# A change to a kernel

A Trainium2 kernel in raw Bass. Each change is traced through the code before it is run; then its result is given, and at the end why.

## The inputs

From the reference program:

~~~python
kernel_name = 'mk_gnn_resnorm_d1_gnn_r8_6ab0a4'
_drawn_inputs = setup_inputs
def setup_inputs(seed: int=0):
    np.random.seed(seed)
    _w = jnp.asarray
    def _rec_inputs():
        import jax
        import jax.numpy as jnp
        _gk = jax.random.key(seed)
        x = -0.0005121 + 1.001 * jax.random.normal(jax.random.fold_in(_gk, 1), (6250, 64), jnp.float32)
        src = jax.random.randint(jax.random.fold_in(_gk, 2), (200000,), 0, 6250, jnp.int32)
        dst = jax.random.randint(jax.random.fold_in(_gk, 3), (200000,), 0, 6250, jnp.int32)
        _o = jnp.argsort(dst, stable=True)
        src = src[_o]
        dst = dst[_o]
        return (x, src, dst)
    x, src, dst = _rec_inputs()
    def _L0_gnn_setup():
        import jax, jax.numpy as jnp
        import numpy as np
        N_NODES = 6250
        N_EDGES = 100000
        IN_CH = 64
        HID = 128
        OUT_CH = 64
        BN_EPS = 1e-05
        key = jax.random.key(seed)
        k = jax.random.split(key, 6)
        x = jax.random.normal(k[0], (N_NODES, IN_CH), dtype=jnp.float32)
        edge_index = jax.random.randint(k[1], (2, N_EDGES), 0, N_NODES, dtype=jnp.int64)
        gamma = jnp.ones((IN_CH,), dtype=jnp.float32)
        beta = jnp.zeros((IN_CH,), dtype=jnp.float32)
        W1 = jax.random.normal(k[2], (2 * IN_CH, HID), dtype=jnp.float32) * 0.05
        b1 = jnp.zeros((HID,), dtype=jnp.float32)
        W2 = jax.random.normal(k[3], (HID, OUT_CH), dtype=jnp.float32) * 0.05
        b2 = jnp.zeros((OUT_CH,), dtype=jnp.float32)
        return {'x': x, 'edge_index': edge_index, 'gamma': gamma, 'beta': beta, 'W1': W1, 'b1': b1, 'W2': W2, 'b2': b2}
    _L0_gnn_all = _L0_gnn_setup()
    _L0_gnn_in = {k: v for k, v in _L0_gnn_all.items() if k in ('gamma', 'beta', 'W1', 'b1', 'W2', 'b2')}
    del _L0_gnn_all
    return {'x': x, 'src': src, 'dst': dst, 'L0_gnn_gamma': _L0_gnn_in['gamma'], 'L0_gnn_beta': _L0_gnn_in['beta'], 'L0_gnn_W1': _L0_gnn_in['W1'], 'L0_gnn_b1': _L0_gnn_in['b1'], 'L0_gnn_W2': _L0_gnn_in['W2'], 'L0_gnn_b2': _L0_gnn_in['b2']}
def setup_inputs(seed=0):
    import zlib
    import numpy as np
    out = dict(_drawn_inputs(seed))
    spreads = {'L0_gnn_gamma': (1.0, 0.2),
     'L0_gnn_beta': (0.0, 0.504),
     'L0_gnn_b1': (0.0, 0.1),
     'L0_gnn_b2': (0.0, 0.1)}
    factors = {}
    for name, (base, spread) in spreads.items():
        noise = np.random.default_rng([zlib.crc32(name.encode()), seed]).standard_normal(out[name].shape)
        drawn = base * np.exp(spread * noise) if base else spread * noise
        out[name] = jnp.asarray(drawn.astype(out[name].dtype))
    for name, factor in factors.items():
        out[name] = (out[name] * factor).astype(out[name].dtype)
    return out
~~~

## The kernel

This version passes the check below. Parts that the changes do not touch are left out, as marked.

~~~python
import concourse.bass as bass
import concourse.mybir as mybir
import numpy as np
from contextlib import ExitStack
def edge_conv_program(nc, x, src, dst, gamma, beta, W1, b1, W2, b2, out):
    f32, i32, bf16 = mybir.dt.float32, mybir.dt.int32, mybir.dt.bfloat16
    ALU, ACT, AX = mybir.AluOpType, mybir.ActivationFunctionType, mybir.AxisListType
    P = 128
    N, C = x.shape
    E = src.shape[0]
    HID = W1.shape[1]
    C1 = C + 1
    TG = 4
    GE = TG * P
    WI = 2
    WE = WI * GE
    SL = 42
    NPC = 3
    SR = SL * NPC
    WB = 7
    NI = -(-E // (2 * WE)) * WI
    NW = -(-(NI // WI) // WB) * WB
    NI = NW * WI
    S = NW * WE
    BASE = (0, E - S)
    TILES = S // P
    SB = 112
    NB = TILES // SB
    PN, TN = P, -(-N // P)
    LR = N - (PN - 1) * TN
    XG = -(-TN // TG)
    TH = -(-TN // 2)
    AG = -(-TH // TG)
    AU = 2 * AG - (TN % 2 if TH % TG == 1 else 0)
    AS = 4
    NOH = 14
    AHEAD = 5
    PICKED = 26
    REST = 8
    NX = 12
    NS = 4
    LB = NW - WB
    GROUPS = [(w, w + WB) for w in range(0, LB, WB)] + [(LB, NW - 2), (NW - 2, NW)]
    ROWS = 64 + SL
    SCALE = -(2.0 ** 112)
    EPS = 1e-5
    FAR = 1.0e6
    GT = -(-E // P)
    ND = 8
    assert C == 64 and HID == P and S <= E < 2 * S and TILES == NB * SB and 0 < LR < TN and PN * TN <= N + SL and TN == 2 * TH - 1 and NW <= P
    assert E - S >= 1 and 2 * S - E >= GE and SB % TG == 0
    total = PICKED * TN
    picked, fill, tiles, taken_at = [], [], 0, []
    for k in range(NI):
        if tiles == (len(picked) + 1) * TN:
            picked.append(k + 1)
        want = total * max(k - 1, 0) // (NI - REST) - tiles
        want = max(0, min(want, 8, (len(picked) + 1) * TN - tiles, total - tiles))
        if k + 1 in picked:
            fill.append([0, 0, (want + 1) // 2, want // 2])
        else:
            fill.append([(want + 3 - q) // 4 for q in range(4)])
        for place in range(4):
            taken_at += [(k, place)] * fill[k][place]
        tiles += want
    gathered = [k for k in range(NI) if k not in picked]
    ends = {w1 * WI + 2: (n, w0 % WB, w0 % WB + w1 - w0) for n, (w0, w1) in enumerate(GROUPS)}
    last_end = ends.pop(NI + 2)
    first_step = [0] + [k + 1 for k in picked]
    assert len(picked) == PICKED and tiles == total and picked[-1] < NI
    def sides(k):
        return 1 if k == 0 else 2
    def landed(g):
        return sum(16 * TG * sides(gathered[q]) for q in range(g % NX, g + 1, NX))
    keys_dram = nc.dram_tensor("keys_dram", [NW, 2 * WE], bf16, kind="Internal").ap()
    reset_dram = nc.dram_tensor("reset_dram", [NW, 2 * WE], bf16, kind="Internal").ap()
    a_dram = nc.dram_tensor("a_dram", [N + SL, NPC, HID], bf16, kind="Internal").ap()
    xp_dram = nc.dram_tensor("xp_dram", [N + SL, C], f32, kind="Internal").ap()
    ctx = ExitStack()
    with ctx:
        def sb(name, shape, dt=f32):
            return ctx.enter_context(nc.sbuf_tensor(name, shape, dt))
        def pb(name, shape, dt=f32):
            return ctx.enter_context(nc.psum_tensor(name, shape, dt))
        def sem(name):
            return ctx.enter_context(nc.semaphore(name))
        ident = sb("ident", [P, P])
        ones = sb("ones", [P, P])
        eps_col = sb("eps_col", [P, 1])
        part_col = sb("part_col", [P, 1])
        upper = sb("upper", [P, 1])
        slot0 = sb("slot0", [P, 1])
        slot_row = sb("slot_row", [P, SL])
        slot_rep = sb("slot_rep", [1, SR])
        slot_key = sb("slot_key", [P, 1])
        zeros = sb("zeros", [P, NPC * HID], bf16)
        zeros_f = sb("zeros_f", [P, C])
        src_t = sb("src_t", [P, 2 * NB * P], i32)
        src_ix = sb("src_ix", [P, NB, SB, 2], i32)
        dst_r = sb("dst_r", [NW, 2, WE + 2], i32)
        win_key = sb("win_key", [NW, 2])
        win_pick = sb("win_pick", [NW, 2])
        step_t = sb("step_t", [P, 2, WE + 1])
        order_col = sb("order_col", [NW, 1])
        down = sb("down", [NW, 2, WE + 1], bf16)
        last_key = sb("last_key", [P, NI, TG, 2])
        first_a = sb("first_a", [1, 2, NW + 1], i32)
        first_o = sb("first_o", [1, 2, NW + 1], i32)
        first_f = sb("first_f", [1, 2, NW + 1])
        span = sb("span", [1, 2, NW])
        order = sb("order", [1, 8])
        in_order = sb("in_order", [1, 1], i32)
        tail_ix = sb("tail_ix", [P, WB], i32)
        tail_f = sb("tail_f", [P, WB])
        tail_far = sb("tail_far", [P, WB])
        xtab = sb("xtab", [P, NPC, TN, C], bf16)
        late = sb("late", [P, 2 * TH * C])
        part = sb("part", [P, C])
        part_sq = sb("part_sq", [P, C])
        w_a = sb("w_a", [P, HID])
        w_b = sb("w_b", [P, HID])
        w_ab = sb("w_ab", [P, HID])
        w_xs = sb("w_xs", [P, HID])
        w2 = sb("w2", [HID, C])
        b1c = sb("b1c", [HID, 1])
        bias1 = sb("bias1", [HID, 1])
        b2b = sb("b2b", [P, C])
        gam = sb("gam", [P, 1])
        bet = sb("bet", [P, 1])
        bn = sb("bn", [P, 6])
        oh = sb("oh", [P, NOH, 2 * GE], bf16)
        node0 = sb("node0", [P, 1])
        minus_key = sb("minus_key", [P, 1])
        xs = sb("xs", [P, NX, TG, 2, C])
        kb = sb("kb", [P, NS, 2 * WE], bf16)
        rb = sb("rb", [P, NS, WE], bf16)
        aw = sb("aw", [SR, NS, 2, HID], bf16)
        hid = sb("hid", [HID, 2, 2, GE])
        runmax = sb("runmax", [P, 2, GE])
        rows = sb("rows", [P, 2, TG * 2, C1])
        xwin = sb("xwin", [ROWS, WB, C])
        bias2 = sb("bias2", [ROWS, WB, C])
        y = sb("y", [ROWS, WB, C])
        norm = sb("norm", [ROWS, 5, WB])
        best = sb("best", [P, 1 + N])
        pair_ix = sb("pair_ix", [P, 2], i32)
        pair = sb("pair", [P, 2, C])
        dst_row = sb("dst_row", [1, P], i32)
        col_row = sb("col_row", [1, P], i32)
        msg = sb("msg", [C1, P])
        acc = sb("acc", [P, C1])
        xblk = sb("xblk", [P, C])
        cen_sq = sb("cen_sq", [P, C])
        nrm = sb("nrm", [P, 5])
        yblk = sb("yblk", [P, C])
        src_tv = src_t[:, :].rearrange("p (h b e) -> p h b e", h=2, b=NB)
        src_b = src_t[0:PN, 0:2 * GE]
        xn = late[:, :].rearrange("p (t c) -> p t c", c=C)
        xn_v = late[:, :].rearrange("p (q a) -> p q a", q=TH)
        xf = late[0:C, 0:2 * P]
        node_key = best[0:PN, 0:GE].bitcast(bf16)
        xg = best[:, GE:3 * GE].rearrange("p (u e) -> p u e", u=2)
        onehot = best[0:SR, 3 * GE:5 * GE].bitcast(bf16).rearrange("p (u h e) -> p u h e", u=2, h=2)
        pick = best[:, 5 * GE:5 * GE + 2 * TG * 2 * SL].rearrange("p (u n s) -> p u n s", u=2, s=SL)
        a_st = oh[:, :, :].rearrange("p n e -> p (n e)")[:, 0:2 * AS * TG * NPC * HID]\
            .rearrange("p (s t h w c) -> p s t h w c", s=AS, t=TG, h=2, w=NPC)
        a_rows = a_st[:, :, :, :, :, :].rearrange("p s t h w c -> p s (t h) (w c)")
        keys = hid[0:NW, 0, :, :].rearrange("p h e -> p (h e)").bitcast(bf16).rearrange("p (h e) -> p h e", h=2)
        reset = hid[0:NW, 1, :, :].rearrange("p h e -> p (h e)").bitcast(bf16).rearrange("p (h e) -> p h e", h=2)
        step = step_t[0:NW, :, :]
        sums = step_t[:, :, :].rearrange("p h e -> p (h e)")[0:ROWS, 0:WB * C].rearrange("p (w c) -> p w c", c=C)
        res, cen = part[:, :], part_sq[:, :]
        xt = best[:, 0:TH * PN]
        xt_v = xt.rearrange("p (q e) -> p q e", e=PN)
        fold = best[:, TH * PN:TH * PN + P]
        stat = best[:, TH * PN + P:TH * PN + P + 16]
        squares = kb[:, :, :].rearrange("p s e -> p (s e)").bitcast(f32)[:, 0:TH * PN]
        src_f = rb[:, :, :].rearrange("p s e -> p (s e)").bitcast(f32)[0:SB, 0:2 * NB * P]\
            .rearrange("p (h b e) -> p h b e", h=2, b=NB)
        last_r = best[0:NW, 8 * GE:8 * GE + 2 * WE].rearrange("p (h e) -> p h e", h=2)
        ps_x = pb("ps_x", [P, GE])
        ps_h = pb("ps_h", [HID, 2, GE])
        ps_m = pb("ps_m", [P, GE])
        ps_acc = pb("ps_acc", [P, GE])
        ps_g = pb("ps_g", [P, GE])
        ps_r = pb("ps_r", [P, GE])
        ps_k = pb("ps_k", [P, GE])
        acc_v = ps_acc[0:ROWS, 0:WB * C1].rearrange("p (w c) -> p w c", c=C1)
        slots_ps = ps_acc[:, GE - SL:GE]
        slots_v = slots_ps.rearrange("p (a n) -> p a n", a=1).to_broadcast([P, TG * 2, SL])
        ps_xt = [ps_x, ps_k]
        ps_a = [ps_x, ps_m, ps_k, ps_r]
# ... lines 193 to 200 left out
        X_PARTS = [(0, 3 * TG), (3 * TG, TH)]
        SRC_GROUPS = [(1, 3), (3, 5), (5, NB)]
        LAST_GROUPS = [(i, h) for i in range(WI) for h in range(2)]
# ... lines 204 to 231 left out
        distance, onehot_ready, pick_ready = sem("distance"), sem("onehot_ready"), sem("pick_ready")
        x_ps, x_sb = sem("x_ps"), sem("x_sb")
        hid_ps, hid_sb = sem("hid_ps"), sem("hid_sb")
        msg_ps, turn_ps, run_ready = sem("msg_ps"), sem("turn_ps"), sem("run_ready")
# ... lines 236 to 244 left out
        def overlapped(ap, start, rows_, width, stride):
            return bass.AP(tensor=ap.tensor, offset=start, ap=[[stride, rows_], [1, width]])
        def unit_tiles(u):
            return min(TG, (TN + 1 - u % 2) // 2 - u // 2 * TG)
        def node_blocks(eng, body):
            with eng.Fori(0, N // P) as b:
                body(b, b * P)
            if N % P:
                body(N // P, N - P)
        def edge_tiles(eng, body):
            with eng.Fori(0, E // P) as i:
                body(i, i * P)
            if E % P:
                body(E // P, E - P)
        @block.sync
        def _(sp):
# ... lines 261 to 282 left out
            def load_src(m):
                if m > 0:
                    sp.wait_ge(node_key_ready, m)
                for h in range(2):
                    e0 = BASE[h] + picked[m] * GE
                    sp.dma_start(src_b[:, h * GE:(h + 1) * GE],
                                 src[e0:e0 + GE].rearrange("(a e) -> a e", a=1).to_broadcast([PN, GE])).then_inc(src_b_in, 16)
# ... lines 290 to 298 left out
            def load_keys(w):
                s = w % NS
                sp.dma_start(kb[0:SR, s, :], keys_dram[w:w + 1, :].to_broadcast([SR, 2 * WE])).then_inc(key_in[s], 16)
            def load_resets(w):
                s = w % NS
                for h in range(2):
                    sp.dma_start(rb[h * C:(h + 1) * C, s, :],
                                 reset_dram[w:w + 1, h * WE:(h + 1) * WE].to_broadcast([C, WE])).then_inc(rst_in[s], 16)
# ... lines 307 to 321 left out
            def starts(ap, last):
                _, firsts = nc.values_load_multi_w_load_instructions(
                    ap, engines=[mybir.EngineType.SP], min_val=0, max_val=last,
                    skip_runtime_bounds_check_because="in_order is set only where every start lies in 0..last")
                return firsts
            def load_table(w):
                s = w % NS
                firsts = starts(first_a[0:1, :, w], N)
                for h in range(2):
                    sp.dma_start(aw[:, s, h, :], a_dram[bass.ds(firsts[h], SL), :, :].rearrange("n w c -> (n w) c")).then_inc(aw_in[s], 16)
            def load_window(w):
                load_keys(w)
                load_table(w)
                load_resets(w)
            def load_nodes(b):
                if b > 0:
                    sp.wait_ge(xwin_used, b)
                for h in range(2):
                    firsts = starts(first_o[0:1, h, b * WB:(b + 1) * WB], N)
                    for p in range(WB):
                        sp.dma_start(xwin[h * 64:h * 64 + SL, p, :], xp_dram[bass.ds(firsts[p], SL), :]).then_inc(xwin_in, 16)
            def store_nodes(b):
                sp.wait_ge(y_ready, b + 1)
                for w in range(b * WB, (b + 1) * WB):
                    if w > 0:
                        sp.wait_ge(y_out, 32 * w)
                    firsts = starts(first_o[0:1, :, w], N - SL)
                    for h in range(2):
                        sp.dma_start(out[bass.ds(firsts[h], SL), :], y[h * 64:h * 64 + SL, w % WB, :]).then_inc(y_out, 16)
            with sp.If(windowed == 1):
# ... lines 352 to 365 left out
                for w in range(NW):
                    sp.wait_ge(run_ready, (w + 1) * WI)
                    if w + NS < NW:
                        load_window(w + NS)
                    if segment < PICKED and (w + 1) * WI > first_step[segment - 1] - 5:
                        load_src(segment)
                        segment += 1
# ... lines 373 to 383 left out
                def node_block(b, first):
                    sp.wait_ge(g_step, b * 6 + 2)
                    sp.dma_start(xblk[:, :], x[bass.ds(first, P), :]).then_inc(g_x_in, 16)
                    sp.wait_ge(g_y, b + 1)
                    sp.dma_start(out[bass.ds(first, P), :], yblk[:, :]).then_inc(g_out, 16)
# ... lines 389 to 391 left out
        def _(pool):
            pool.memset(ident[:, :], 0.0).then_inc(consts_ready, 1)
            pool.wait_ge(consts_ready, 1)
            pool.affine_select(out=ident[:, :], in_=ident[:, :], compare_op=ALU.not_equal, fill=1.0, base=0,
                               pattern=[[-1, P]], channel_multiplier=1).then_inc(consts_ready, 1)
            pool.iota(slot_row[:, :], pattern=[[1, SL]], base=1, channel_multiplier=0,
# ... lines 398 to 402 left out
            def gather(g):
                k = gathered[g]
                u = g % NX
                if g >= NX:
                    pool.wait_ge(x_ps, g - NX + 1)
                b, q = divmod(k * TG, SB)
                for t in range(TG):
                    for h in range(sides(k)):
                        pool.indirect_dma_start(xs[:, u, t, h, :], None, x[:, :],
                                                bass.IndirectOffsetOnAxis(ap=src_ix[:, b, q + t, h:h + 1], axis=0))\
                            .then_inc(rows_in[u], 16)
# ... lines 414 to 422 left out
                def scatter(p):
                    pool.indirect_dma_start(out[:, :], bass.IndirectOffsetOnAxis(ap=tail_ix[0:ROWS, p:p + 1], axis=0),
                                            y[:, p, :], None, bounds_check=N - 1, oob_is_err=False).then_inc(tail_out, 16)
# ... lines 426 to 436 left out
                def edge_tile(i, first):
                    loaded = pool.to_reg(i * 48 + 48)
                    pool.wait_ge(src_ix_ready, 2)
                    pool.wait_ge(g_in, loaded)
                    for side in range(2):
                        pool.indirect_dma_start(pair[:, side, :], None, x[:, :],
                                                bass.IndirectOffsetOnAxis(ap=pair_ix[:, side:side + 1], axis=0)).then_inc(g_pair_in, 16)
                edge_tiles(pool, edge_tile)
        @block.scalar
        def _(act):
# ... lines 447 to 472 left out
            def x_hi_piece(g):
                t0, t1 = g * TG, min(TN, g * TG + TG)
                act.activation(xtab[0:PN, 0, t0:t1, :], xn[0:PN, t0:t1, :], ACT.Copy).then_inc(x_hi, 1)
# ... lines 476 to 480 left out
            def split_hi(u):
                n = unit_tiles(u)
                act.wait_ge(a_ps, u // 2 + 1)
                if u >= 2 * AS and u % 2 == 0:
                    act.wait_ge(a_out[u // 2 % AS], 32 * (u // (2 * AS)))
                act.activation(a_st[0:PN, u // 2 % AS, 0:n, u % 2, 0, :],
                               ps_a[u % 4][0:PN, 0:n * HID].rearrange("p (t c) -> p t c", c=HID), ACT.Copy).then_inc(a_hi, 1)
            def split_mid(u):
                n = unit_tiles(u)
                act.wait_ge(a_rest, u + 1)
                act.activation(a_st[0:PN, u // 2 % AS, 0:n, u % 2, 1, :],
                               ps_a[u % 4][0:PN, 0:n * HID].rearrange("p (t c) -> p t c", c=HID), ACT.Copy).then_inc(a_mid, 1)
# ... lines 493 to 500 left out
            def last_piece(n, i, h):
                act.wait_ge(last_ps, n + 1)
                act.activation(last_v[:, :, :, i, h], ps_r[:, 0:TG * NW].rearrange("p (t w) -> p t w", w=NW), ACT.Copy).then_inc(last_ready, 1)
            def node_keys(m):
                act.wait_ge(src_b_in, 32 * m + 32)
                if m > 0:
                    act.wait_ge(node_ps, m)
                act.activation(node_key, src_b, ACT.Identity, bias=node0[0:PN, :]).then_inc(node_key_ready, 1)
# ... lines 509 to 531 left out
            with act.If(windowed == 1):
                def x_mid_piece(g):
                    t0, t1 = g * TG, min(TN, g * TG + TG)
                    act.wait_ge(x_rest, g + 1)
                    act.activation(xtab[0:PN, 1, t0:t1, :], xn[0:PN, t0:t1, :], ACT.Copy).then_inc(x_mid, 1)
                def norm_square(n, c0, c1):
                    act.wait_ge(end_step, n * ND + 6)
                    if n > 0:
                        act.wait_ge(y_out, 32 * WB * min(n, LB // WB))
                    act.activation(y[:, c0:c1, :], bias2[:, c0:c1, :], ACT.Square).then_inc(end_sq, 1)
                def norm_std(n, c0, c1):
                    act.wait_ge(end_step, n * ND + 7)
                    act.activation(norm[:, 3, c0:c1], norm[:, 2, c0:c1], ACT.Sqrt, bias=eps_col[0:ROWS, :], scale=1.0 / C).then_inc(end_std, 1)
                act.wait_ge(x_ps, 1)
                act.activation(xg[:, 0, :], ps_x[:, :], ACT.Copy).then_inc(x_sb, 1)
                segment = 1
                for k in range(NI + 2):
                    if k + 1 in picked:
                        act.wait_ge(segment_ps, picked.index(k + 1) + 1)
                        act.wait_ge(hid_ps, k)
                        act.activation(xg[:, (k + 1) % 2, :], ps_g[:, :], ACT.Copy).then_inc(x_sb, 1)
                    if 1 <= k <= 2:
                        last_piece(2 * k - 1, *LAST_GROUPS[2 * k - 1])
# ... lines 555 to 559 left out
                    if k + 1 in gathered:
                        act.wait_ge(x_ps, gathered.index(k + 1) + 1)
                        if k >= 1:
                            act.wait_ge(hid_ps, k)
                        act.activation(xg[:, (k + 1) % 2, :], ps_x[:, :], ACT.Copy).then_inc(x_sb, 1)
                    if k < NI:
                        act.wait_ge(hid_ps, k + 1)
# ... lines 567 to 574 left out
                    for g in range(2 * k, min(2 * k + 2, XG)):
                        x_mid_piece(g)
                    if segment < PICKED and k == first_step[segment - 1] + 1:
                        node_keys(segment)
                        segment += 1
# ... lines 580 to 586 left out
                def edge_tile(i, first):
                    act.wait_ge(g_merged, i * P + 1)
                    act.dma_start(pair_ix[:, 0:1], src[bass.ds(first, P)].rearrange("(p a) -> p a", a=1)).then_inc(g_in, 16)
                    act.dma_start(pair_ix[:, 1:2], dst[bass.ds(first, P)].rearrange("(p a) -> p a", a=1)).then_inc(g_in, 16)
                    act.dma_start(dst_row[:, :], dst[bass.ds(first, P)].rearrange("(a e) -> a e", a=1)).then_inc(g_in, 16)
                    act.wait_ge(g_x_ps, i + 1)
                    act.activation(xf, ps_x[0:C, 0:2 * P], ACT.Copy).then_inc(g_x_sb, 1)
                    act.wait_ge(g_hid_ps, i + 1)
                    act.activation(hid[:, 0, 0, 0:P], ps_h[:, 0, 0:P], ACT.Relu, bias=bias1[:, :]).then_inc(g_hid_sb, 1)
                edge_tiles(act, edge_tile)
                def node_block(b, first):
                    act.wait_ge(g_acc_ps, b + 1)
                    act.wait_ge(g_step, b * 6 + 1)
                    act.activation(acc[:, :], ps_acc[:, 0:C1], ACT.Copy).then_inc(g_acc_sb, 1)
                    act.wait_ge(g_step, b * 6 + 11)
                    act.activation(cen_sq[:, :], cen[:, :], ACT.Square, accum_out=nrm[:, 2:3]).then_inc(g_sq, 1)
                    act.wait_ge(g_sq, b + 1)
                    act.activation(nrm[:, 3:4], nrm[:, 2:3], ACT.Sqrt, bias=eps_col[:, :], scale=1.0 / C).then_inc(g_std, 1)
                node_blocks(act, node_block)
        @block.vector
        def _(dve):
            done = [0]
            def chain(ins):
                done[0] += 1
                ins.then_inc(dve_step, 1)
                dve.wait_ge(dve_step, done[0])
# ... lines 613 to 671 left out
            def split_rest(u):
                n = unit_tiles(u)
                bank = ps_a[u % 4][0:PN, 0:n * HID].rearrange("p (t c) -> p t c", c=HID)
                dve.wait_ge(a_hi, u + 1)
                dve.tensor_tensor(bank, bank, a_st[0:PN, u // 2 % AS, 0:n, u % 2, 0, :], ALU.subtract).then_inc(a_rest, 1)
            def split_lo(u):
                n = unit_tiles(u)
                bank = ps_a[u % 4][0:PN, 0:n * HID].rearrange("p (t c) -> p t c", c=HID)
                dve.wait_ge(a_mid, u + 1)
                dve.tensor_tensor(a_st[0:PN, u // 2 % AS, 0:n, u % 2, 2, :], bank, a_st[0:PN, u // 2 % AS, 0:n, u % 2, 1, :],
                                  ALU.subtract).then_inc(a_lo, 1)
            def take_src(n):
                b0, b1 = SRC_GROUPS[n]
                dve.wait_ge(src_ps, n + 2)
                dve.tensor_copy(src_ix[:, b0:b1, :, :],
                                ps_src[(n + 1) % 2][:, 0:(b1 - b0) * 2 * SB].rearrange("p (b h q) -> p b q h", h=2, q=SB))\
                    .then_inc(src_ix_ready, 1)
            dve.wait_ge(step_ready, 1)
            dve.tensor_scalar(reset[:, :, :], step[:, :, 0:WE], SCALE, None, ALU.mult).then_inc(reset_ready, 1)
            split_rest(0)
            for u in range(AU):
                if u + 1 < AU:
                    split_rest(u + 1)
                if u == 0:
                    dve.wait_ge(src_in, 32)
                    dve.tensor_copy(src_f[:, :, 1:NB, :], src_tv[0:SB, :, 1:NB, :]).then_inc(src_f_ready, 1)
                split_lo(u)
                if u in (3, 5, 7):
                    take_src((u - 3) // 2)
            dve.wait_ge(bias_ps, 1)
            dve.tensor_tensor(bias1[:, :], ps_bias, b1c[:, :], ALU.add).then_inc(weights_ready, 1)
            dve.wait_ge(win_in, 32)
            chain(dve.memset(first_a[:, 0, 0:1], 0))
            chain(dve.tensor_copy(first_f[:, :, :], first_a[:, :, :]))
            dve.sem_inc(firsts_ready, 1)
            chain(dve.tensor_copy(first_o[:, :, :], first_a[:, :, :]))
            chain(dve.tensor_copy(first_o[:, 1, 0:1], first_a[:, 0, NW:NW + 1]))
            chain(dve.tensor_tensor(span[:, :, :], first_f[:, :, 1:NW + 1], first_f[:, :, 0:NW], ALU.subtract))
            chain(dve.tensor_reduce(order[:, 0:1], span[:, :, :].rearrange("a h w -> a (h w)"), AX.X, ALU.max))
            chain(dve.tensor_scalar(order[:, 1:2], order[:, 0:1], -1.0, float(SL - 1), ALU.mult, ALU.add))
            chain(dve.tensor_scalar(order[:, 0:1], dst_r[0:1, 1, GE:GE + 1], -1.0, -1.0, ALU.mult, ALU.add))
            chain(dve.tensor_tensor(order[:, 2:3], order[:, 0:1], first_f[:, 0, NW:NW + 1], ALU.add))
            chain(dve.tensor_scalar(order[:, 0:1], first_f[:, 0, LB - 1:LB], -1.0, -float(SL), ALU.mult, ALU.add))
            chain(dve.tensor_tensor(order[:, 3:4], order[:, 0:1], first_f[:, 0, NW:NW + 1], ALU.add))
            chain(dve.tensor_scalar(order[:, 4:5], first_f[:, 1, LB - 1:LB], -1.0, float(N - SL), ALU.mult, ALU.add))
            dve.wait_ge(order_ps, 1)
            chain(dve.tensor_scalar(order[:, 5:6], ps_order, -1.0, None, ALU.mult))
            chain(dve.tensor_reduce(order[:, 6:7], order[:, 1:6], AX.X, ALU.min))
            dve.tensor_scalar(in_order[:, :], order[:, 6:7], 0.0, None, ALU.is_ge).then_inc(flag_ready, 1)
            chain(dve.memset(ps_acc[:, 0:GE - SL], 0.0))
            chain(dve.tensor_copy(slots_ps, slot_row[:, :]))
            dve.wait_ge(tail_ps, 1)
            chain(dve.tensor_scalar(tail_f[0:ROWS, :], ps_tail[:, 0:WB], slot0[0:ROWS, :], None, ALU.add))
            chain(dve.tensor_tensor(tail_far[0:ROWS, :], tail_f[0:ROWS, :], ps_tail[:, 1:WB + 1], ALU.is_ge))
            dve.scalar_tensor_tensor(tail_ix[0:ROWS, :], tail_far[0:ROWS, :], FAR, tail_f[0:ROWS, :], ALU.mult, ALU.add).then_inc(tail_ready, 1)
            chain(dve.tensor_copy(win_pick[:, :], win_key[:, :]))
            chain(dve.tensor_scalar(win_pick[0:1, 1:2], first_f[:, 0, NW:NW + 1], -1.0, None, ALU.add))
            dve.wait_ge(a_ps, AG)
            for h in range(2):
                chain(dve.tensor_scalar(last_r[:, h, :], dst_r[:, h, 1:WE + 1], win_pick[:, h:h + 1], None, ALU.subtract))
                dve.scalar_tensor_tensor(last_r[:, h, :], step[:, h, 1:WE + 1], 0.0, last_r[:, h, :], ALU.is_gt, ALU.mult).then_inc(last_r_ready, 1)
            dve.wait_ge(keys_out, 48)
            for s in range(AS):
                dve.wait_ge(a_out[s], 32 * len(range(s, AG, AS)))
            dve.wait_ge(flag_ready, 1)
            windowed = dve.value_load(in_order[0:1, 0:1], min_val=0, max_val=1)
            with dve.If(windowed == 1):
                def take_nodes(m):
                    dve.wait_ge(node_key_ready, m + 1)
                    if m > 0:
                        dve.wait_ge(oh_ready, m * TN)
                    dve.tensor_copy(ps_k[0:PN, :], node_key.bitcast(f32)).then_inc(node_ps, 1)
                    dve.wait_ge(node_ps, m + 1)
                def x_rest_piece(g):
                    t0, t1 = g * TG, min(TN, g * TG + TG)
                    dve.wait_ge(x_hi, g + 1)
                    dve.tensor_tensor(xn[0:PN, t0:t1, :], xn[0:PN, t0:t1, :], xtab[0:PN, 0, t0:t1, :], ALU.subtract).then_inc(x_rest, 1)
                def x_lo_piece(g):
                    t0, t1 = g * TG, min(TN, g * TG + TG)
                    dve.wait_ge(x_mid, g + 1)
                    dve.tensor_tensor(xtab[0:PN, 2, t0:t1, :], xn[0:PN, t0:t1, :], xtab[0:PN, 1, t0:t1, :], ALU.subtract).then_inc(x_lo, 1)
                def node_onehot(n):
                    if n % TN == 0:
                        take_nodes(n // TN)
                    if n >= NOH:
                        step, place = taken_at[n - NOH]
                        if place == 1:
                            dve.wait_ge(turn_ps, step - 1)
                        else:
                            dve.wait_ge(msg_ps, step if place == 0 else step + 1)
                    dve.tensor_scalar(oh[0:PN, n % NOH, :], node_keys_ps, n % TN + 0.5, None, ALU.is_equal).then_inc(oh_ready, 1)
                def norm_sum(n, c0, c1):
                    wn = c1 - c0
                    dve.wait_ge(acc_ps, n + 1)
                    dve.tensor_tensor(bias2[:, c0:c1, :], acc_v[:, c0:c1, C:C1].to_broadcast([ROWS, wn, C]),
                                      b2b[0:ROWS, :].rearrange("p (a c) -> p a c", a=1).to_broadcast([ROWS, wn, C]),
                                      ALU.mult).then_inc(end_step, 1)
                    dve.wait_ge(end_step, n * ND + 1)
                    dve.tensor_tensor(sums[:, c0:c1, :], acc_v[:, c0:c1, 0:C], bias2[:, c0:c1, :], ALU.add).then_inc(end_step, 1)
                    dve.wait_ge(end_step, n * ND + 2)
                    dve.sem_inc(acc_free, 1)
                    dve.wait_ge(xwin_in, 32 * WB * min(n + 1, NW // WB))
                    dve.scalar_tensor_tensor(sums[:, c0:c1, :], sums[:, c0:c1, :], 0.0, xwin[:, c0:c1, :], ALU.max, ALU.add)\
                        .then_inc(end_step, 1)
                    dve.wait_ge(end_step, n * ND + 3)
                    dve.sem_inc(xwin_used, 1)
                    dve.tensor_reduce(norm[:, 0, c0:c1], sums[:, c0:c1, :], AX.X, ALU.add).then_inc(end_step, 1)
                    dve.wait_ge(end_step, n * ND + 4)
                    dve.tensor_scalar(norm[:, 1, c0:c1], norm[:, 0, c0:c1], 1.0 / C, None, ALU.mult).then_inc(end_step, 1)
                    dve.wait_ge(end_step, n * ND + 5)
                    dve.tensor_tensor(bias2[:, c0:c1, :], sums[:, c0:c1, :],
                                      norm[:, 1, c0:c1].rearrange("p (w a) -> p w a", a=1).to_broadcast([ROWS, wn, C]),
                                      ALU.subtract).then_inc(end_step, 1)
                def norm_var(n, c0, c1):
                    dve.wait_ge(end_sq, n + 1)
                    dve.tensor_reduce(norm[:, 2, c0:c1], y[:, c0:c1, :], AX.X, ALU.add).then_inc(end_step, 1)
                def norm_scale(n, c0, c1):
                    wn = c1 - c0
                    dve.wait_ge(end_std, n + 1)
                    dve.reciprocal(norm[:, 4, c0:c1], norm[:, 3, c0:c1]).then_inc(end_step, 1)
                    dve.wait_ge(end_step, n * ND + 8)
                    dve.tensor_tensor(y[:, c0:c1, :], bias2[:, c0:c1, :],
                                      norm[:, 4, c0:c1].rearrange("p (w a) -> p w a", a=1).to_broadcast([ROWS, wn, C]),
                                      ALU.mult).then_inc(y_ready, 1)
                n = done_pe = 0
                for k in range(NI + 2):
                    if k < NI:
                        done_pe += sum(fill[k])
                    upto = min(done_pe + AHEAD, total)
                    j = k - 2
                    if j >= 0:
                        w, i = divmod(j, WI)
                        s = w % NS
                        dve.wait_ge(msg_ps, j + 1)
                        if i == 0:
                            dve.wait_ge(rst_in[s], 32 * (w // NS + 1))
                        if j > 0:
                            dve.wait_ge(run_ready, j)
                        dve.tensor_tensor_scan(runmax[:, j % 2, :], rb[:, s, i * GE:(i + 1) * GE], ps_m[:, :],
                                               runmax[:, (j + 1) % 2, GE - 1:GE], ALU.add, ALU.max).then_inc(run_ready, 1)
                    for g in range(2 * k, min(2 * k + 2, XG)):
                        x_rest_piece(g)
                    for g in range(max(0, 2 * k - 2), min(2 * k, XG)):
                        x_lo_piece(g)
                    if k - 2 in ends:
                        norm_scale(*ends[k - 2])
                    for n in range(n, max(n, upto - 4)):
                        node_onehot(n)
                    n = max(n, upto - 4)
                    if j >= 0:
                        if j + 1 < NI:
                            dve.wait_ge(msg_ps, j + 2)
                        else:
                            dve.wait_ge(turn_ps, j + 1)
                        if j == 0:
                            dve.wait_ge(last_ready, len(LAST_GROUPS))
                        dve.tensor_tensor(pick[:, j % 2, :, :], slots_v,
                                          last_key[:, j, :, :].rearrange("p t h -> p (t h)")
                                          .rearrange("p (n a) -> p n a", a=1).to_broadcast([P, TG * 2, SL]),
                                          ALU.is_equal).then_inc(pick_ready, 1)
                    if k in ends:
                        norm_sum(*ends[k])
                    for n in range(n, upto):
                        node_onehot(n)
                    n = upto
                    if k - 1 in ends:
                        norm_var(*ends[k - 1])
                norm_sum(*last_end)
                norm_var(*last_end)
                norm_scale(*last_end)
            with dve.Else():
                dve.wait_ge(node_key_ready, 1)
                dve.wait_ge(last_r_ready, 2)
                dve.memset(best[0:C, :], SCALE).then_inc(g_msg, 1)
                dve.memset(best[C:C1, :], 0.0).then_inc(g_msg, 1)
                dve.memset(msg[C:C1, :], 1.0).then_inc(g_msg, 1)
                def edge_tile(i, first):
                    dve.wait_ge(g_in, i * 48 + 48)
                    dve.tensor_scalar(col_row[:, :], dst_row[:, :], 1.0, None, ALU.add).then_inc(g_col, 1)
                    dve.wait_ge(g_msg_ps, i + 1)
                    dve.wait_ge(g_col, i + 1)
                    dve.tensor_copy(msg[0:C, :], ps_m[0:C, 0:P]).then_inc(g_msg, 1)
                    with dve.Fori(0, P) as e:
                        node = dve.value_load(col_row[0:1, bass.ds(e, 1)], min_val=0, max_val=N)
                        dve.wait_ge(g_msg, i + 4)
                        dve.wait_ge(g_merged, i * P + e + 1)
                        dve.tensor_tensor(best[0:C1, bass.ds(node, 1)], best[0:C1, bass.ds(node, 1)], msg[:, bass.ds(e, 1)],
                                          ALU.max).then_inc(g_merged, 1)
                edge_tiles(dve, edge_tile)
                def node_block(b, first):
                    dve.wait_ge(g_merged, GT * P + 1)
                    dve.tensor_copy(msg[:, :], best[0:C1, bass.ds(first + 1, P)]).then_inc(g_block, 1)
                    n0 = b * 6 + 6
                    dve.wait_ge(g_acc_sb, b + 2)
                    dve.scalar_tensor_tensor(res[:, :], b2b[:, :], acc[:, C:C1], acc[:, 0:C], ALU.mult, ALU.add).then_inc(g_step, 1)
                    dve.wait_ge(g_x_in, b * 16 + 16)
                    dve.wait_ge(g_step, n0 + 1)
                    dve.scalar_tensor_tensor(res[:, :], res[:, :], 0.0, xblk[:, :], ALU.max, ALU.add).then_inc(g_step, 1)
                    dve.wait_ge(g_step, n0 + 2)
                    dve.tensor_reduce(nrm[:, 0:1], res[:, :], AX.X, ALU.add).then_inc(g_step, 1)
                    dve.wait_ge(g_step, n0 + 3)
                    dve.tensor_scalar(nrm[:, 1:2], nrm[:, 0:1], 1.0 / C, None, ALU.mult).then_inc(g_step, 1)
                    dve.wait_ge(g_step, n0 + 4)
                    dve.tensor_scalar(cen[:, :], res[:, :], nrm[:, 1:2], None, ALU.subtract).then_inc(g_step, 1)
                    dve.wait_ge(g_std, b + 1)
                    dve.reciprocal(nrm[:, 4:5], nrm[:, 3:4]).then_inc(g_step, 1)
                    dve.wait_ge(g_out, b * 16 + 16)
                    dve.wait_ge(g_step, n0 + 6)
                    dve.tensor_scalar(yblk[:, :], cen[:, :], nrm[:, 4:5], None, ALU.mult).then_inc(g_y, 1)
                node_blocks(dve, node_block)
        @block.tensor
        def _(pe):
            pe.wait_ge(consts_ready, 2)
            pe.wait_ge(src_f_ready, 1)
            for h in range(2):
                last = pe.transpose(ps_src[0][:, h * SB:(h + 1) * SB], src_f[:, h, 0, :], ident[0:SB, 0:SB])
            last.then_inc(src_ps, 1)
            for g in range(AG):
                q0, q1 = g * TG, min(TH, g * TG + TG)
                for n in range(2):
                    if q0 == X_PARTS[n][0]:
                        pe.wait_ge(x_in[n], 48)
                if g >= 2:
                    pe.wait_ge(xt_sb, g - 1)
                for q in range(q0, q1):
                    last = pe.transpose(ps_xt[g % 2][:, (q - q0) * PN:(q - q0 + 1) * PN], xn_v[0:PN, q, :], ident[0:PN, 0:PN])
                last.then_inc(xt_ps, 1)
            pe.wait_ge(fold_sum_ready, 2)
            pe.wait_ge(part_ready, 1)
            pe.matmul(ps_sum, fold, stat[:, AG:AG + 1], start=True, stop=True).then_inc(sum_ps, 1)
            pe.wait_ge(consts_ready, 4)
            pe.matmul(ps_slot, slot_rep[:, :], ones[0:1, 0:1], start=True, stop=True).then_inc(slot_ps, 1)
            pe.wait_ge(sq_ready, 1)
            pe.matmul(ps_var, fold, stat[:, AG + 2:AG + 3], start=True, stop=True).then_inc(var_ps, 1)
            def transpose_src(n):
                b0, b1 = SRC_GROUPS[n]
                for b in range(b0, b1):
                    for h in range(2):
                        c0 = ((b - b0) * 2 + h) * SB
                        last = pe.transpose(ps_src[(n + 1) % 2][:, c0:c0 + SB], src_f[:, h, b, :], ident[0:SB, 0:SB])
                last.then_inc(src_ps, 1)
            def table_tiles(g):
                q0, q1 = g * TG, min(TH, g * TG + TG)
                if g >= 2:
                    pe.wait_ge(a_lo, 2 * g - 2)
                for q in range(q0, q1):
                    for h in range(min(2, TN - 2 * q)):
                        last = pe.matmul(ps_a[(2 * g + h) % 4][0:PN, (q - q0) * HID:(q - q0 + 1) * HID],
                                         xt[h * C:(h + 1) * C, q * PN:(q + 1) * PN], w_ab[h * C:(h + 1) * C, :], start=True, stop=True)
                last.then_inc(a_ps, 1)
            pe.wait_ge(slot_key_ready, 1)
            pe.wait_ge(fold_ready, 1)
            table_tiles(0)
            pe.wait_ge(fold_ready, 2)
            pe.matmul(ps_bias, w_a[0:C, :], bn[0:C, 5:6], start=True, stop=True).then_inc(bias_ps, 1)
            for g in range(AG):
                if g + 1 < AG:
                    table_tiles(g + 1)
                if g == 0:
                    pe.wait_ge(src_f_ready, 2)
                    transpose_src(0)
                if g == 1:
                    pe.wait_ge(src_ix_ready, 2)
                    transpose_src(1)
                if g == 4:
                    pe.wait_ge(src_ix_ready, 3)
                    transpose_src(2)
            pe.wait_ge(order_ready, 1)
            pe.matmul(ps_order, order_col[:, :], ones[0:NW, 0:1], start=True, stop=True).then_inc(order_ps, 1)
            pe.wait_ge(firsts_ready, 1)
            pe.wait_ge(a_lo, AU)
            pe.matmul(ps_tail[0:64, :], ones[0:1, 0:64], first_f[:, 0, LB:NW + 1], start=True, stop=True)
            pe.matmul(ps_tail[64:ROWS, :], ones[0:1, 0:SL], first_f[:, 1, LB:NW + 1], start=True, stop=True).then_inc(tail_ps, 1)
            pe.wait_ge(weights_ready, 2)
            pe.wait_ge(tail_ready, 1)
            pe.wait_ge(ones_ready, 4)
            pe.wait_ge(flag_ready, 1)
            windowed = pe.value_load(in_order[0:1, 0:1], min_val=0, max_val=1)
            with pe.If(windowed == 1):
                def select(n):
                    t = n % TN
                    if n < TN and t % TG == 0:
                        pe.wait_ge(x_lo, t // TG + 1)
                    pe.wait_ge(oh_ready, n + 1)
                    for w in range(NPC):
                        for h in range(2):
                            last = pe.matmul(ps_g[h * C:(h + 1) * C, :], xtab[0:PN, w, t, :], oh[0:PN, n % NOH, h * GE:(h + 1) * GE],
                                             start=(t == 0 and w == 0), stop=(t == TN - 1 and w == NPC - 1))
                    if t == TN - 1:
                        last.then_inc(segment_ps, 1)
                def last_piece(m, i, h):
                    pe.wait_ge(last_r_ready, h + 1)
                    if m >= 1:
                        pe.wait_ge(last_ready, m)
                    for t in range(TG):
                        e0 = (i * TG + t) * P
                        last = pe.transpose(ps_r[:, t * NW:(t + 1) * NW], last_r[:, h, e0:e0 + P], ident[0:NW, 0:NW])
                    last.then_inc(last_ps, 1)
                n = 0
                def select_some(k, place):
                    nonlocal n
                    for _ in range(fill[k][place] if k < NI else 0):
                        select(n)
                        n += 1
                def rows_across(k):
                    g = gathered.index(k)
                    pe.wait_ge(rows_in[g % NX], landed(g))
                    for t in range(TG):
                        last = pe.transpose(ps_x[:, t * P:(t + 1) * P], xs[:, g % NX, t, :, :].rearrange("p h c -> p (h c)"), ident[:, :])
                    last.then_inc(x_ps, 1)
                pe.wait_ge(zeros_ready, 4)
                rows_across(0)
                for k in range(NI + 2):
                    select_some(k, 0)
                    j = k - 1
                    if 0 <= j < NI:
                        pe.wait_ge(hid_sb, 2 * (j + 1))
                        if j > 0:
                            pe.wait_ge(run_ready, j)
                        for h in range(2):
                            last = pe.matmul(ps_m[h * C:(h + 1) * C, :], w2[:, :], hid[:, j % 2, h, :], start=True, stop=True)
                        last.then_inc(msg_ps, 1)
                    if 1 <= k <= 2:
                        last_piece(2 * k - 1, *LAST_GROUPS[2 * k - 1])
                    select_some(k, 1)
                    j = k - 2
                    if j >= 0:
                        pe.wait_ge(run_ready, j + 1)
                        if j == 0:
                            pe.wait_ge(last_ready, len(LAST_GROUPS))
                        for t in range(TG):
                            last = pe.transpose(ps_r[:, t * P:(t + 1) * P], runmax[:, j % 2, t * P:(t + 1) * P], ident[:, :])
                        last.then_inc(turn_ps, 1)
                    if k < NI:
                        pe.wait_ge(x_sb, k + 1)
                    if k + 1 in gathered:
                        rows_across(k + 1)
                    if k < NI:
                        w, i = divmod(k, WI)
                        s = w % NS
                        pe.wait_ge(onehot_ready, k + 1)
                        if i == 0:
                            pe.wait_ge(aw_in[s], 32 * (w // NS + 1))
                        for h in range(2):
                            pe.matmul(ps_h[:, h, :], aw[:, s, h, :], onehot[:, k % 2, h, :], start=True, stop=False)
                        for h in range(2):
                            last = pe.matmul(ps_h[:, h, :], w_xs[h * C:(h + 1) * C, :], xg[h * C:(h + 1) * C, k % 2, :],
                                             start=False, stop=True)
                        last.then_inc(hid_ps, 1)
                    if k <= 1:
                        last_piece(2 * k, *LAST_GROUPS[2 * k])
                    if k + 1 in picked:
                        pe.wait_ge(x_sb, k + 2)
                    select_some(k, 2)
                    j = k - 2
                    if j >= 0:
                        w, i = divmod(j, WI)
                        p = w % WB
                        pe.wait_ge(rows_sb, j + 1)
                        pe.wait_ge(pick_ready, j + 1)
                        group = [g for g, (w0, w1) in enumerate(GROUPS) if w0 <= w < w1][0]
                        if group > 0 and j == GROUPS[group][0] * WI:
                            pe.wait_ge(acc_free, group)
                        for t in range(TG):
                            for h in range(2):
                                last = pe.matmul(ps_acc[h * 64:h * 64 + SL, p * C1:(p + 1) * C1], pick[:, j % 2, t * 2 + h, :],
                                                 rows[:, j % 2, t * 2 + h, :], start=(i == 0 and t == 0),
                                                 stop=(i == WI - 1 and t == TG - 1))
                        if j == GROUPS[group][1] * WI - 1:
                            last.then_inc(acc_ps, 1)
                    select_some(k, 3)
            with pe.Else():
                def edge_tile(i, first):
                    gathered = pe.to_reg(i * 32 + 32)
                    pe.wait_ge(consts_ready, 4)
                    pe.wait_ge(g_pair_in, gathered)
                    for side in range(2):
                        last = pe.transpose(ps_x[0:C, side * P:(side + 1) * P], pair[:, side, :], ident[:, :])
                    last.then_inc(g_x_ps, 1)
                    pe.wait_ge(g_x_sb, i + 1)
                    pe.matmul(ps_h[:, 0, 0:P], w_xs[0:C, :], xf[:, 0:P], start=True, stop=False)
                    pe.matmul(ps_h[:, 0, 0:P], w_ab[0:C, :], xf[:, P:2 * P], start=False, stop=True).then_inc(g_hid_ps, 1)
                    pe.wait_ge(g_hid_sb, i + 1)
                    pe.matmul(ps_m[0:C, 0:P], w2[:, :], hid[:, 0, 0, 0:P], start=True, stop=True).then_inc(g_msg_ps, 1)
                edge_tiles(pe, edge_tile)
                def node_block(b, first):
                    pe.wait_ge(g_acc_sb, b + 1)
                    pe.wait_ge(g_block, b + 1)
                    pe.transpose(ps_acc[:, 0:C1], msg[:, :], ident[0:C1, 0:C1]).then_inc(g_acc_ps, 1)
                node_blocks(pe, node_block)
_INS = ["x", "src", "dst", "L0_gnn_gamma", "L0_gnn_beta", "L0_gnn_W1", "L0_gnn_b1", "L0_gnn_W2", "L0_gnn_b2"]
def kernel(**inputs):
    import concourse.bacc as bacc
    from concourse.bass_utils import run_bass_kernel_spmd as run
    nc = bacc.Bacc("TRN2", target_bir_lowering=False, num_devices=1)
    arrays, args = {}, []
    for name in _INS:
        a = np.ascontiguousarray(inputs[name])
        arrays[f"in_{name}"] = a
        args.append(nc.dram_tensor(f"in_{name}", a.shape, mybir.dt.from_np(a.dtype), kind="ExternalInput").ap())
    out = nc.dram_tensor("out_0", inputs["x"].shape, mybir.dt.float32, kind="ExternalOutput").ap()
    edge_conv_program(nc, *args, out)
    r = run(nc, [arrays], core_ids=[0])
    return r.results[0]["out_0"]
~~~

## The check

Each version is built for the chip and then run in the instruction-level simulator with its race detector on. The run must end, and the outputs must be finite and agree with the reference within bounds. A version can fail by a data race, a semaphore race, a deadlock, NaN or inf, wrong values, a read of memory that it has not written, or a refusal by the build. The simulator fills memory that was never written with NaN and refuses most reads of bytes that still belong to an earlier tile.

## Change 1, to the kernel above

~~~diff
--- before.py
+++ after.py
@@ -34,8 +34,8 @@
     AU = 2 * AG - (TN % 2 if TH % TG == 1 else 0)
     AS = 4
     NOH = 14
-    AHEAD = 5
-    PICKED = 26
+    AHEAD = 6
+    PICKED = 27
     REST = 8
     NX = 12
     NS = 4
@@ -56,10 +56,7 @@
             picked.append(k + 1)
         want = total * max(k - 1, 0) // (NI - REST) - tiles
         want = max(0, min(want, 8, (len(picked) + 1) * TN - tiles, total - tiles))
-        if k + 1 in picked:
-            fill.append([0, 0, (want + 1) // 2, want // 2])
-        else:
-            fill.append([(want + 3 - q) // 4 for q in range(4)])
+        fill.append([0, want, 0, 0] if k + 1 in picked else [want, 0, 0, 0])
         for place in range(4):
             taken_at += [(k, place)] * fill[k][place]
         tiles += want
@@ -993,6 +990,8 @@
                         last.then_inc(msg_ps, 1)
                     if 1 <= k <= 2:
                         last_piece(2 * k - 1, *LAST_GROUPS[2 * k - 1])
+                    if k + 1 in picked:
+                        pe.wait_ge(x_sb, k + 2)
                     select_some(k, 1)
                     j = k - 2
                     if j >= 0:
@@ -1020,8 +1019,6 @@
                         last.then_inc(hid_ps, 1)
                     if k <= 1:
                         last_piece(2 * k, *LAST_GROUPS[2 * k])
-                    if k + 1 in picked:
-                        pe.wait_ge(x_sb, k + 2)
                     select_some(k, 2)
                     j = k - 2
                     if j >= 0:
~~~

### Trace

1. The hunks in order.
- `AHEAD` goes 5→6 and `PICKED` 26→27. These set `total`, `picked`, `gathered` and DVE's look-ahead into `oh` (14 slots, `oh_ready`).
- `fill`: all tiles of a step go to place 0, or to place 1 where `k + 1 in picked`. This touches `taken_at` and the slot waits on `msg_ps`/`turn_ps`.
- PE gains `pe.wait_ge(x_sb, k + 2)` before `select_some(k, 1)`.
- PE loses that same wait before `select_some(k, 2)`.

2. Constants. E=200000 and WE=1024 give NW=98 and NI=196. TN=49, total=27·49=1323, NI-REST=188. With m=k-1 the target is 1323m//188 = 7m + floor(7m/188), with at most 8 tiles a step. First trips: m=1..7 take 7 each, so 49 tiles are done at k=8. At k=9 `picked` gets 10. Six steps give at most 48 tiles, so each segment takes seven steps and ends at k=7s+1; the last entry is 192 < 196. The asserts hold.

3. Does the moved `x_sb` wait block PE? At k=9 it needs `x_sb` 11. ACT's copy at its own k=9 waits `segment_ps` 1 (tile 48, PE step 8) and `hid_ps` 9 (PE step 8). Both come before the wait in PE's program. The old place-2 selects in such a step are now zero, so the removed wait guards nothing there. `ps_g` is restarted (t=0) only by place 1 after the wait, so the copy precedes the overwrite. ACT lines 555-559 and 567-574 are not printed, so their waits cannot be traced here. The printed part shows no cycle.

4. Are `oh` slots reused too early? For tile n, DVE looks at tile n-14. Place 0 of a step is followed on PE by that step's message matmul, which brings `msg_ps` to `step`. Place 1 is followed by the transpose that brings `turn_ps` to step-1. The Trainium skill states that matmuls complete in program order, so both waits cover the reads. The furthest look-back is done_pe+6-1-14 = done_pe-9, an earlier step even when want=8. Reuse is covered.

5. Does DVE make one-hots before PE needs them? All of a step's tiles now precede `last.then_inc(msg_ps, 1)` in a non-picked step. DVE at step k makes tiles to `upto - 4`, then executes `dve.wait_ge(msg_ps, j + 2)`, which is `msg_ps` k, and only afterwards makes the last four. Middle trip: upto=done_pe+6, so upto-4=done_pe+2, which covers the step. Near the end `upto = min(done_pe + AHEAD, total)` is clipped, and the margin may vanish there.

6. The last segments by hand. Segment 26 (m=176..182) starts at 1225: targets 1238, 1245, 1252, 1259, 1266, 1273 give six steps of 8, reaching 1273, then one tile to 1274. Segment 27:
- m=183, target 1287: 8 → 1282.
- m=184: 8 → 1290. m=185: 8 → 1298. m=186: 8 → 1306.
- m=187 (k=188), target 1315: 8 → 1314.
- m=188 (k=189), target 1323: 9 capped to 8 → 1322.
- m=189 (k=190): 1 → 1323.

7. DVE at k=188: upto=min(1314+6,1323)=1320, so by the end of that step 1320 one-hots exist. DVE at k=189: upto=min(1328,1323)=1323 and upto-4=1319. The first loop is `range(1320, max(1320, 1319))`, which is empty. Then j=187 and DVE waits `msg_ps` 189.

8. PE at k=189: 190 is not in `picked` (185, then 192), so `fill[189]=[8,0,0,0]`. `select_some(189, 0)` takes tiles 1314..1321. At tile 1320 `pe.wait_ge(oh_ready, n + 1)` needs 1321, while `oh_ready` is 1320. The increment of `msg_ps` to 189 (j=188) comes after this select. PE waits for DVE and DVE for PE. No other printed line increments `oh_ready` inside the windowed branch.

9. Could the former version meet this? With tiles spread over four places, only about two preceded the message, so the clipped look-ahead still covered them. The new packing removes that slack.

10. Weighing: the `x_sb` move and slot reuse close on their waits. The cycle at step 189 follows from build-time counts and holds on every schedule of the windowed branch; nothing printed fails earlier. A deadlock is the forecast.

Verdict before the run: it deadlocks (chance of passing: 4 in 100).

### Result

The version deadlocked.

~~~text
DeadlockException: Deadlock detected!
simulate(): machine quiescent with 34 timeline(s) still parked — deadlock:
  core 0 I-12132: parked on SemWait { wait: SyncWait { sync_type: semaphore, id: 199, ant_name: Some("turn_ps"), wait_mode: sem_ge_imm, wait_value: Some(188), wait_reg: None }, receive_overhead_ns: 8 }
  core 0 I-16586: parked on SemWait { wait: SyncWait { sync_type: semaphore, id: 198, ant_name: Some("msg_ps"), wait_mode: sem_ge_imm, wait_value: Some(189), wait_reg: None }, receive_overhead_ns: 7 }
  core 0 I-31910: parked on SemWait { wait: SyncWait { sync_type: semaphore, id: 189, ant_name: Some("oh_ready"), wait_mode: sem_ge_imm, wait_value: Some(1321), wait_reg: None }, receive_overhead_ns: 29 }
[cut]
~~~

## Trying a fix

Step 8 found this: `oh_ready` 1321 is PE's wait, `msg_ps` 189 DVE's; `turn_ps` 188, likely a left-out ACT wait, trails PE's stuck step 189. The early one-hot bound must reach `done_pe` despite clipping; bounding it there keeps the new packing.

~~~diff
--- before.py
+++ after.py
@@ -813,7 +813,8 @@
                     if k - 2 in ends:
                         norm_scale(*ends[k - 2])
-                    for n in range(n, max(n, upto - 4)):
+                    early = max(n, done_pe, upto - 4)
+                    for n in range(n, early):
                         node_onehot(n)
-                    n = max(n, upto - 4)
+                    n = early
                     if j >= 0:
                         if j + 1 < NI:
~~~

At step 189 DVE now makes tiles 1320 and 1321 before waiting for `msg_ps` 189, so PE's eight selects can finish. Their slots held tiles 1306 and 1307, read at step 188 and covered by `msg_ps` 188, which DVE has already awaited. Tile 1322 follows before step 190 needs it. Unclipped steps keep `upto - 4`. A fault in the last steps, hidden so far, is the remaining risk; it looks small. Chance of passing: 92 in 100.

The patched version passed the check.

The run confirms that the bound at `done_pe` cures the deadlock; the patched version was not run on a chip. The change's packing, `AHEAD`, `PICKED` and the moved wait all stay. The order changes at step 189 alone: tiles 1320 and 1321 come before the wait on `msg_ps` and the `pick` write. The printed code shows no second place to mend. Placing `turn_ps` 188 in ACT is a guess at left-out lines.

## Why change 1 failed

A producer must finish everything that its consumer uses before the signal that the producer itself awaits. The rule comes from the two program orders: DVE waits for PE's message, and PE selects place 0 before it.

Before the change, place 0 held at most (8 + 3) // 4 = 2 tiles, and the step before had already made up to five tiles ahead, or all that remained. A chip would hang as well: the Trainium skill (Debugging Trainium Hangs) lists an unsatisfiable set of waits as a cause.

The trace in hindsight. The forecast was right. Steps 6 to 8 decided it, and their counts hold. Step 5 raised the doubt about clipping "near the end", and step 7 settled it with numbers. Step 3 left ACT lines 555-559 and 567-574 untraced and said so; the patched version still holds the moved `x_sb` wait, so that move does not deadlock in simulation. The same pass supports step 4's slot reuse at the new `AHEAD`, in the simulator only.

To carry over. When work is packed ahead of a signal its producer also waits for, recount the producer's look-ahead at every step, and above all in the last ones, where a clip such as `min(done_pe + AHEAD, total)` can remove the margin that middle steps have.
